# A change to a kernel

A Trainium2 kernel in Tile. Each change is traced through the code before it is run; then its result is given, and at the end why.

## The inputs

From the reference program:

~~~python
kernel_name = 'mk_adj_resnorm_d2_adj_512_b98d68'
def setup_inputs(seed: int = 0):
    np.random.seed(seed)
    _w = jnp.asarray
    def _rec_inputs():
        import jax
        import jax.numpy as jnp
        _gk = jax.random.key(seed)
        x = -0.0002928 + 1 * jax.random.normal(jax.random.fold_in(_gk, 1), (32, 512, 512), jnp.float32)
        _a = jax.random.bernoulli(jax.random.fold_in(_gk, 2), 0.0625, (512, 512))
        _a = jnp.logical_or(_a, jnp.swapaxes(_a, -1, -2))
        _a = jnp.logical_or(_a, jnp.eye(512, dtype=bool))
        _af = _a.astype(jnp.float32)
        adj = _af
        return x, adj
    x, adj = _rec_inputs()
    def _L0_gnn_setup():
        import jax, jax.numpy as jnp
        import numpy as np
        B, N, D = (4, 2048, 512)
        H, HD = (8, 64)
        key = jax.random.key(seed)
        ks = jax.random.split(key, 6)
        x = jax.random.normal(ks[0], (B, N, D), dtype=jnp.float32)
        adj = (jax.random.uniform(ks[1], (N, N)) < 0.1).astype(jnp.float32)
        adj = jnp.maximum(adj, jnp.eye(N, dtype=jnp.float32))
        s = 0.02
        Wq = jax.random.normal(ks[2], (D, H * HD), dtype=jnp.float32) * s
        Wk = jax.random.normal(ks[3], (D, H * HD), dtype=jnp.float32) * s
        Wv = jax.random.normal(ks[4], (D, H * HD), dtype=jnp.float32) * s
        bq = jnp.zeros((H * HD,), dtype=jnp.float32)
        bk = jnp.zeros((H * HD,), dtype=jnp.float32)
        bv = jnp.zeros((H * HD,), dtype=jnp.float32)
        return {'x': x, 'adj': adj, 'Wq': Wq, 'bq': bq, 'Wk': Wk, 'bk': bk, 'Wv': Wv, 'bv': bv}
    _L0_gnn_all = _L0_gnn_setup()
    _L0_gnn_in = {k: v for k, v in _L0_gnn_all.items() if k in ('Wq', 'bq', 'Wk', 'bk', 'Wv', 'bv', )}
    del _L0_gnn_all
    def _L1_gnn_setup():
        import jax, jax.numpy as jnp
        import numpy as np
        B, N, D, O = (8, 4096, 512, 512)
        key = jax.random.key(seed)
        k1, k2, k3, k4 = jax.random.split(key, 4)
        x = jax.random.normal(k1, (B, N, D), dtype=jnp.float32)
        adj = jax.random.uniform(k2, (N, N), dtype=jnp.float32)
        weight = jax.random.normal(k3, (D, O), dtype=jnp.float32) * 0.02
        bias = jax.random.normal(k4, (O,), dtype=jnp.float32) * 0.02
        return {'x': x, 'adj': adj, 'weight': weight, 'bias': bias}
    _L1_gnn_all = _L1_gnn_setup()
    _L1_gnn_in = {k: v for k, v in _L1_gnn_all.items() if k in ('weight', 'bias', )}
    del _L1_gnn_all
    return {
        "x": x,
        "adj": adj,
        "L0_gnn_Wq": _L0_gnn_in["Wq"],
        "L0_gnn_bq": _L0_gnn_in["bq"],
        "L0_gnn_Wk": _L0_gnn_in["Wk"],
        "L0_gnn_bk": _L0_gnn_in["bk"],
        "L0_gnn_Wv": _L0_gnn_in["Wv"],
        "L0_gnn_bv": _L0_gnn_in["bv"],
        "L1_gnn_weight": _L1_gnn_in["weight"],
        "L1_gnn_bias": _L1_gnn_in["bias"],
    }
~~~

## The kernel

This version passes the check below. Parts that the changes do not touch are left out, as marked.

~~~python
from contextlib import ExitStack
import concourse.bass as bass
import concourse.tile as tile
from concourse import mybir
from concourse.masks import make_identity
from concourse._compat import with_exitstack
FP = mybir.dt.float32
FR = mybir.dt.float32r
I32 = mybir.dt.int32
U8 = mybir.dt.uint8
AF = mybir.ActivationFunctionType
ALU = mybir.AluOpType
AX = mybir.AxisListType
EPS = 1e-5
NEG = -1.0e9
P = 128
HD = 64
EPSILON = 2.0 ** -12
SHRINK = 1.0 - 2.0 ** -13
SQ = 32
TURNS = 6
GROUP = 4
BOUND = 1.0e20
def load_row(nc, pool, v, name):
    t = pool.tile([P, v.shape[0]], FP, name=name)
    nc.sync.dma_start(t, bass.AP(tensor=v.tensor, offset=v.offset, ap=[[0, P], [1, v.shape[0]]]))
    return t
def load_col(nc, pool, v, name):
    t = pool.tile([P, v.shape[0] // P], FP, name=name)
    nc.sync.dma_start(t, v.rearrange("(c p) -> p c", p=P))
    return t
def load_weight(pool, w, name, queue):
    t = pool.tile([P, w.shape[0] // P, w.shape[1]], FP, name=name)
    queue.dma_start(t, w.rearrange("(c p) f -> p c f", p=P))
    return t
@with_exitstack
def general_kernel(ctx: ExitStack, tc, x, adj, Wq, bq, Wk, bk, Wv, bv, W1, b1, out):
    nc = tc.nc
    B, N, D = x.shape
    H = Wq.shape[1] // HD
    NB, DB = N // P, D // P
    root = float(HD) ** 0.5
    consts = ctx.enter_context(tc.tile_pool(name="g_consts", bufs=1))
    work = ctx.enter_context(tc.tile_pool(name="g_work", bufs=1))
    psum = ctx.enter_context(tc.tile_pool(name="g_psum", bufs=1, space=bass.MemoryType.PSUM))
    ident = consts.tile([P, P], FP, name="g_ident")
    make_identity(nc, ident)
    eps = consts.tile([P, 1], FP, name="g_eps")
# ... lines 49 to 51 left out
    wv = load_weight(consts, Wv, "g_wv", nc.scalar)
    w1 = load_weight(consts, W1, "g_w1", nc.scalar)
    bq_c = load_col(nc, consts, bq, "g_bq")
    bk_c = load_col(nc, consts, bk, "g_bk")
    bv_r = load_row(nc, consts, bv, "g_bv")
    b1_r = load_row(nc, consts, b1, "g_b1")
    adj_s = consts.tile([P, NB, N], FP, name="g_adj")
    nc.sync.dma_start(adj_s, adj.rearrange("(c p) m -> p c m", p=P))
    mask = consts.tile([P, NB, N], FP, name="g_mask")
    nc.vector.tensor_scalar(mask, adj_s, 0.0, NEG * root, op0=ALU.is_equal, op1=ALU.mult)
    def transpose(dst, src):
        for c in range(NB):
            pt = psum.tile([P, NB, P], FP, name="g_pt")
            for m in range(NB):
                nc.tensor.transpose(pt[:, m, :], src[:, c, m * P:(m + 1) * P], ident)
            nc.vector.tensor_copy(dst[:, :, c * P:(c + 1) * P], pt)
    def product(dst, left, right, bias=None, col=None):
        for r in range(NB):
            pm = psum.tile([P, N], FP, name="g_pm")
            for d in range(DB):
                nc.tensor.matmul(pm, left[:, d, r * P:(r + 1) * P], right[:, d, :],
                                 start=(d == 0), stop=(d == DB - 1))
            if bias is not None:
                nc.vector.tensor_add(dst[:, r, :], pm, bias)
            elif col is not None:
                nc.vector.tensor_scalar(dst[:, r, :], pm, col[:, r:r + 1], None, op0=ALU.add)
            else:
                nc.vector.tensor_copy(dst[:, r, :], pm)
    def norm(rows):
        stat = work.tile([P, NB, 2], FP, name="g_stat")
        for c in range(NB):
            st = work.tile([P, nc.vector.BN_STATS_DIM], FP, name="g_bnst")
            nc.vector.bn_stats(st, rows[:, c, :])
            nc.vector.bn_aggr(stat[:, c, :], st)
        rstd = work.tile([P, NB], FP, name="g_rstd")
        nc.scalar.activation(rstd, stat[:, :, 1], AF.Sqrt, bias=eps)
        nc.vector.reciprocal(rstd, rstd)
        for c in range(NB):
            nc.vector.tensor_scalar(rows[:, c, :], rows[:, c, :], stat[:, c, 0:1], rstd[:, c:c + 1],
                                    op0=ALU.subtract, op1=ALU.mult)
    adjT = consts.tile([P, NB, N], FP, name="g_adjT")
    transpose(adjT, adj_s)
    with tc.For_i(0, B, 1) as b:
        rows = work.tile([P, NB, D], FP, name="g_x")
        nc.sync.dma_start(rows, x[bass.ds(b, 1)].rearrange("o (c p) d -> p (o c) d", p=P))
        flip = work.tile([P, NB, N], FP, name="g_flip")
        transpose(flip, rows)
        q = work.tile([P, NB, N], FP, name="g_q")
        k = work.tile([P, NB, N], FP, name="g_k")
        v = work.tile([P, NB, D], FP, name="g_v")
        product(q, wq, flip, col=bq_c)
        product(k, wk, flip, col=bk_c)
        product(v, flip, wv, bias=bv_r)
        for c in range(NB):
            for h in range(H):
                lanes, hp = slice((h % 2) * HD, (h % 2 + 1) * HD), h // 2
                ps = psum.tile([P, N], FP, name="g_ps")
                nc.tensor.matmul(ps, q[lanes, hp, c * P:(c + 1) * P], k[lanes, hp, :], start=True, stop=True)
                neg = work.tile([P, N], FP, name="g_neg")
                nmax = work.tile([P, 1], FP, name="g_nmax")
                total = work.tile([P, 1], FP, name="g_sum")
                nc.vector.tensor_tensor_reduce(neg, ps, mask[:, c, :], scale=-1.0 / root, scalar=3.0e38,
                                               op0=ALU.add, op1=ALU.min, accum_out=nmax)
                e = work.tile([P, 1, N], FP, name="g_e")
                nc.scalar.activation(e[:, 0, :], neg, AF.Exp, bias=nmax, scale=-1.0, accum_out=total)
                pt = psum.tile([P, NB, P], FP, name="g_pt")
                for j in range(NB):
                    nc.tensor.transpose(pt[:, j, :], e[:, 0, j * P:(j + 1) * P], ident)
                et = work.tile([P, NB, P], FP, name="g_et")
                nc.vector.tensor_copy(et, pt)
                po = psum.tile([P, HD], FP, name="g_po")
# ... lines 123 to 126 left out
                att = work.tile([P, HD], FP, name="g_att")
                nc.vector.tensor_scalar(att, po, total, None, op0=ALU.mult)
                row = rows[:, c, h * HD:(h + 1) * HD]
                nc.vector.tensor_add(row, row, att)
        norm(rows)
        y = work.tile([P, NB, N], FP, name="g_flip")
# ... lines 133 to 135 left out
        z = work.tile([P, NB, D], FP, name="g_v")
        product(z, y, w1)
        nc.vector.tensor_add(rows, rows, z)
        norm(rows)
        nc.sync.dma_start(out[bass.ds(b, 1)].rearrange("o (c p) d -> p (o c) d", p=P), rows)
def gnn_resnorm_kernel(tc, *args):
    nc = tc.nc
    with tc.tile_pool(name="verdict", bufs=1) as keep:
        verdict = keep.tile([1, 1], I32, name="verdict")
        fast_kernel(tc, verdict, *args)
        amiss = nc.values_load(verdict[0:1, 0:1], min_val=0, max_val=1,
                               skip_runtime_bounds_check_because="it is a comparison's result, 0 or 1")
        with tc.If(amiss > 0):
            general_kernel(tc, *args)
HIGH, REST, BOTH = 0, 1, 2
@with_exitstack
def fast_kernel(ctx: ExitStack, tc, verdict, x, adj, Wq, bq, Wk, bk, Wv, bv, W1, b1, out):
    nc = tc.nc
    B, N, D = x.shape
    H = Wq.shape[1] // HD
    HP = H // 2
    NB = N // P
    DB = D // P
    assert N == 512 and D == 512 and H * HD == D and B > 3
    root = float(HD) ** 0.5
    consts = ctx.enter_context(tc.tile_pool(name="consts", bufs=1))
    work = ctx.enter_context(tc.tile_pool(name="work", bufs=2))
    psum = ctx.enter_context(tc.tile_pool(name="psum", bufs=1, space=bass.MemoryType.PSUM))
    passing = ctx.enter_context(tc.tile_pool(name="passing", bufs=2, space=bass.MemoryType.DRAM))
    ctx.enter_context(tc.manual_schedule())
    def bank(*shape):
        return psum.tile([P, *shape], FP, name="bank", tag="bank", bufs=8)
    def plain(t):
        return t.bitcast(FP)
    X, IN, TURN = {}, {}, {}
    def rows_tile(b):
        if b == B - 1:
            return work.tile([P, NB, D], FP, name="xlast", tag="wv", bufs=1)
        return work.tile([P, NB, D], FP, name="xs", bufs=2)
    def load(b):
        X[b] = rows_tile(b)
        nc.sync.dma_start(X[b], x[b].rearrange("(c p) d -> p c d", p=P))
    def load_block(b, c):
        IN[b, c] = work.tile([P, D], FP, name="xin", tag="turn", bufs=TURNS)
        (nc.scalar if c % 2 else nc.sync).dma_start(IN[b, c], x[b, c * P:(c + 1) * P, :])
    def load_squares(b, d):
        if b < B:
            IN[b, d] = work.tile([P, N // SQ, SQ], FP, name="xin", tag="turn", bufs=TURNS)
            place_squares(IN[b, d], x[b], d)
    def place_squares(t, rows, d):
        for i in range(P // SQ):
            cols = rows[:, d * P + i * SQ:d * P + (i + 1) * SQ]
            nc.sync.dma_start(t[i * SQ:(i + 1) * SQ, :, :], cols.rearrange("(j r) f -> r j f", r=SQ))
    RAW = {}
    def load_raw(which, w, m):
        if m % 2 == 0:
            RAW[which, m // 2] = work.tile([P, 2, DB, P], FP, name="e", bufs=8)
        nc.sync.dma_start(RAW[which, m // 2][:, m % 2, :, :],
                          w[:, m * P:(m + 1) * P].rearrange("(c p) f -> p c f", p=P))
    def load_halves(which, w, name, bufs):
        for i in range(2):
            RAW[which, i] = work.tile([P, 2, D], FP, name=name, bufs=bufs)
            nc.sync.dma_start(RAW[which, i], w[2 * i * P:2 * (i + 1) * P, :].rearrange("(c p) f -> p c f", p=P))
    for c in range(NB):
        load_block(0, c)
    load_raw("q", Wq, 0)
    load_raw("k", Wk, 0)
    bq_c = load_col(nc, consts, bq, "bq_c")
    bk_c = load_col(nc, consts, bk, "bk_c")
    for m in range(1, DB):
        load_raw("q", Wq, m)
        load_raw("k", Wk, m)
    last_chunk = work.tile([P, 3, DB, P], FR, name="last_chunk", tag="xs", bufs=2)
    adj_s = work.tile([P, NB, N // SQ, SQ], FP, name="xs", bufs=2)
    for c in range(NB):
        place_squares(adj_s[:, c, :, :], adj, c)
    load_halves("v", Wv, "e", 8)
    bv_r = load_row(nc, consts, bv, "bv_r")
    ident = consts.tile([P, P], FP, name="ident")
    make_identity(nc, ident)
    ones = consts.tile([P, 1], FP, name="ones")
    nc.gpsimd.memset(ones, 1.0)
    eps = consts.tile([P, 1], FP, name="eps")
    nc.gpsimd.memset(eps, EPS)
    zero = consts.tile([P, 1], FP, name="zero")
    nc.gpsimd.memset(zero, 0.0)
    watched = consts.tile([P, 2, NB, GROUP], FP, name="watched")
    nc.gpsimd.memset(watched, 0.0)
    adjT = work.tile([P, NB, N], FR, name="adjT", bufs=1)
    inexact = consts.tile([P, NB], FP, name="inexact")
    gap = consts.tile([P, NB, N], U8, name="gap")
    def adjacency(c):
        turned = TURN["adj", c] = work.tile([P, N], FP, name="turned_adj", tag="turn", bufs=TURNS)
        nc.vector.transpose(turned, adj_s[:, c, :, :].rearrange("p j f -> p (j f)"))
        nc.vector.tensor_scalar(gap[:, c, :], turned, 0.0, None, op0=ALU.is_equal)
    def keep_adjacency(c):
        nc.scalar.activation(adjT[:, c, :], TURN.pop(("adj", c)), AF.Copy)
    def load_adjacency_rows(c):
        IN["adj", c] = work.tile([P, N], FP, name="adj_rows", tag="turn", bufs=TURNS)
        nc.sync.dma_start(IN["adj", c], adj[c * P:(c + 1) * P, :])
    def look_for_low_half(c):
        rows = IN.pop(("adj", c))
        kept = work.tile([P, N], FR, name="kept", tag="turn", bufs=TURNS)
        nc.scalar.activation(kept, rows, AF.Copy)
        nc.vector.tensor_tensor(rows, rows, plain(kept), op=ALU.not_equal)
        nc.vector.tensor_reduce(inexact[:, c:c + 1], rows, axis=AX.X, op=ALU.add)
    XT, QT, KT, V = {}, {}, {}, {}
    PAIRS = GROUP // 2
    def split_high(high, a):
        nc.scalar.activation(high, a, AF.Copy, scale=EPSILON * SHRINK)
    def split_rest(rest, high, a):
        nc.vector.scalar_tensor_tensor(rest, plain(high), -1.0 / EPSILON, a, op0=ALU.mult, op1=ALU.add)
    def split_both(both, high, rest, engine=nc.gpsimd):
        engine.tensor_sub(both, plain(high), plain(rest))
    def high_of_weight(high, w):
        nc.scalar.activation(high, w, AF.Copy, scale=SHRINK / EPSILON)
    def rest_of_weight(rest, high, w):
        nc.vector.scalar_tensor_tensor(rest, w, 1.0 / EPSILON, plain(high), op0=ALU.mult, op1=ALU.subtract)
    def both_of_weight(both, high, rest):
        nc.vector.scalar_tensor_tensor(both, plain(high), -EPSILON, plain(rest), op0=ALU.mult, op1=ALU.add)
    def shrunk(w):
        temp = work.tile([P, N], FR, name="temp", tag="turn", bufs=TURNS)
        nc.scalar.activation(temp, w, AF.Copy, scale=SHRINK)
        return temp
    shared = [work.tile([P, DB, N], FR, name=f"factors{f}", bufs=1) for f in (HIGH, REST, BOTH)]
    def factors():
        return shared
    def x_transpose(c):
        if c == 0:
            XT[0] = factors()
        pt = bank(DB, P)
        for d in range(DB):
            nc.tensor.transpose(pt[:, d, :], IN[0, c][:, d * P:(d + 1) * P], ident)
        high, rest = (XT[0][f][:, :, c * P:(c + 1) * P] for f in (HIGH, REST))
        split_high(high, pt)
        split_rest(rest, high, pt)
    def x_both(c, engine):
        split_both(*(XT[0][f][:, :, c * P:(c + 1) * P] for f in (BOTH, HIGH, REST)), engine)
    def turn_squares(b, d):
        TURN[b, d] = work.tile([P, N], FP, name="turn", bufs=TURNS)
        nc.vector.transpose(TURN[b, d], IN.pop((b, d)).rearrange("p j f -> p (j f)"))
    def high_of_x(b, d):
        if d == 0:
            XT[b] = factors()
        split_high(XT[b][HIGH][:, d, :], TURN[b, d])
    def rest_of_x(b, d):
        high, rest = (XT[b][f][:, d, :] for f in (HIGH, REST))
        split_rest(rest, high, TURN.pop((b, d)))
    def both_of_x(b, d):
        split_both(*(XT[b][f][:, d, :] for f in (BOTH, HIGH, REST)))
    def turns(b):
        return [(turn_squares, b, d) for d in range(DB)] if b < B else []
    def splits_of_x(b):
        return [[(f, b, d) for d in range(DB)] if b < B else [] for f in (high_of_x, rest_of_x, both_of_x)]
    SEQUENCE = [(which, m) for m in range(DB) for which in "qk"]
    CHUNK, KEPT = {}, {}
    AHEAD = 3
    MADE = {}
    def chunk():
        return [work.tile([P, DB, P], FR, name=f"stream{f}", bufs=AHEAD) for f in (HIGH, REST, BOTH)]
    def make_chunk(n):
        which, m = SEQUENCE[n]
        if n < DB:
            made = [early[:, n, f, :, :] for f in (HIGH, REST, BOTH)]
        elif n < DB + AHEAD:
            made = chunk()
        else:
            made = [last_chunk[:, f, :, :] for f in (HIGH, REST, BOTH)]
        MADE[n] = CHUNK[0, which, m] = made
        high_of_weight(made[HIGH], RAW[which, m // 2][:, m % 2, :, :])
    def rest_of_chunk(n):
        which, m = SEQUENCE[n]
        made = MADE[n]
        rest_of_weight(made[REST], made[HIGH], RAW[which, m // 2][:, m % 2, :, :])
    def both_of_chunk(n):
        made = MADE[n]
        both_of_weight(made[BOTH], made[HIGH], made[REST])
    def finish_chunk(n):
        rest_of_chunk(n)
        both_of_chunk(n)
    def keep_chunk(n):
        which, m = SEQUENCE[n]
        kept = passing.tile([P, 3, DB, P], FP, name=f"kept_{which}{m}", bufs=1)
        KEPT[which, m] = [kept[:, f, :, :] for f in (HIGH, REST, BOTH)]
        made = MADE.pop(n)
        if DB <= n < DB + AHEAD:
            for f in (HIGH, REST, BOTH):
                nc.sync.dma_start(kept[:, f, :, :], plain(made[f]))
        else:
            nc.sync.dma_start(kept, plain(last_chunk if n >= DB else early[:, n, :, :, :]))
    def fetch_chunk(n):
        b, (which, m) = n // len(SEQUENCE), SEQUENCE[n % len(SEQUENCE)]
        if b >= B:
            return
        CHUNK[b, which, m] = chunk()
        for part, kept in zip(CHUNK[b, which, m], KEPT[which, m]):
            nc.sync.dma_start(plain(part), kept)
    def one_pass(f, pm, left, right, blocks=range(DB)):
        for d in blocks:
            nc.tensor.matmul(pm, left(f, d), right(f, d), start=(f != REST and d == 0),
                             stop=(f != HIGH and d == DB - 1))
    def three_passes(near, far, left, right):
        for f, pm in ((HIGH, near), (REST, near), (BOTH, far)):
            one_pass(f, pm, left, right)
    def finish_projection(b, which, m, near, far):
        bias, store = {"q": (bq_c, QT), "k": (bk_c, KT)}[which]
        t = store[b, m] = work.tile([P, N], FP, name=which, tag=f"{which}{m // PAIRS}", bufs=PAIRS)
        nc.scalar.activation(t, near, AF.Identity, bias=bias[:, m:m + 1], scale=1.0 + EPSILON)
        nc.vector.tensor_add(t, far, t)
    def project(b, which, m):
        n = b * len(SEQUENCE) + SEQUENCE.index((which, m))
        near, far = bank(N), bank(N)
        w, xt = CHUNK.pop((b, which, m)), XT[b]
        three_passes(near, far, lambda f, d: w[f][:, d, :], lambda f, d: xt[f][:, d, :])
        if b == 0:
            return [(finish_projection, b, which, m, near, far)]
        if (which, m) in SEQUENCE[:-AHEAD]:
            fetch_chunk(n + AHEAD)
        finish_projection(b, which, m, near, far)
    def project_first_two():
        ends = []
        xt = XT[0]
        for which, m in SEQUENCE[:2]:
            ends.append((CHUNK[0, which, m], bank(N), bank(N)))
        for f in (HIGH, REST, BOTH):
            for w, near, far in ends:
                one_pass(f, far if f == BOTH else near, lambda f, d: w[f][:, d, :], lambda f, d: xt[f][:, d, :])
        return [(finish_projection, 0, which, m, near, far) for (which, m), (w, near, far) in zip(SEQUENCE, ends)]
    def project_values(b, r):
        near, far = bank(N), bank(N)
        xt = XT[b]
        three_passes(near, far, lambda f, d: xt[f][:, d, r * P:(r + 1) * P], lambda f, d: wv[:, f, d, :])
        t = V[b, r] = work.tile([P, N], FP, name="v", bufs=NB)
        nc.vector.scalar_tensor_tensor(t, near, 1.0 + EPSILON, bv_r, op0=ALU.mult, op1=ALU.add)
        nc.vector.tensor_add(t, far, t)
    def projections(b):
        return [(project, b, which, m) for which, m in SEQUENCE] if b < B else []
    def values(b):
        return [(project_values, b, r) for r in range(NB)] if b < B else []
    STAT, RSTD, SHIFT, HIGHS, LOWS = {}, {}, {}, {}, {}
    def statistics(b, which, c):
        if b + which not in STAT:
            STAT[b + which] = work.tile([P, 2 * NB, 2], FP, name="stat", bufs=3)
            RSTD[b + which] = work.tile([P, 2 * NB], FP, name="rstd", bufs=3)
            SHIFT[b + which] = work.tile([P, 2 * NB], FP, name="shift", bufs=3)
        st = work.tile([P, nc.vector.BN_STATS_DIM], FP, name="bnst")
        nc.vector.bn_stats(st, X[b][:, c, :])
        nc.vector.bn_aggr(STAT[b + which][:, which * NB + c, :], st)
    def square_root(t, slots):
        nc.scalar.activation(RSTD[t][:, slots], STAT[t][:, slots, 1], AF.Sqrt, bias=eps)
    def invert_root(t, slots):
        rstd = RSTD[t][:, slots]
        nc.vector.reciprocal(rstd, rstd)
        for slot in range(slots.start, slots.stop):
            nc.vector.tensor_scalar(SHIFT[t][:, slot:slot + 1], STAT[t][:, slot, 0:1], RSTD[t][:, slot:slot + 1], -1.0,
                                    op0=ALU.mult, op1=ALU.mult)
    def normalise(t, slot):
        row = X[t - slot // NB][:, slot % NB, :]
        nc.scalar.activation(row, row, AF.Identity, bias=SHIFT[t][:, slot:slot + 1],
                             scale=RSTD[t][:, slot:slot + 1])
    def split(b, d):
        cols = X[b][:, :, d * P:(d + 1) * P]
        room = d // PAIRS if b == B - 2 else 0
        high = work.tile([P, NB, P], FR, name="high", tag=f"q{room}", bufs=PAIRS)
        low = work.tile([P, NB, P], FR, name="low", tag=f"k{room}", bufs=PAIRS)
        HIGHS[b, d], LOWS[b, d] = high, low
        nc.scalar.activation(high, cols, AF.Copy)
        nc.gpsimd.tensor_sub(low, cols, plain(high))
    def store(b, blocks=None):
        for c in blocks or ():
            nc.sync.dma_start(out[b, c * P:(c + 1) * P, :], X[b][:, c, :])
        if blocks is None:
            nc.sync.dma_start(out[b].rearrange("(c p) d -> p c d", p=P), X[b])
    YT = {}
    def split_y(b, d, pm, engine=nc.gpsimd):
        high, rest, both = (YT[b][f][:, d, :] for f in range(3))
        split_high(high, pm)
        split_rest(rest, high, pm)
        split_both(both, high, rest, engine)
    def aggregate(b, d):
        if d == 0:
            YT[b] = factors()
        pm = bank(N)
        parts = [part[:, m, :] for part in (HIGHS.pop((b, d)), LOWS.pop((b, d))) for m in range(NB)]
        for n, part in enumerate(parts):
            nc.tensor.matmul(pm, part, adjT[:, n % NB, :], start=(n == 0), stop=(n == 2 * NB - 1))
        if b < B - 2 and d + PAIRS < DB:
            split(b, d + PAIRS)
        split_y(b, d, pm)
    def split_rows(b, c):
        halves = work.tile([P, 2, D], FR, name="halves", tag="e", bufs=8)
        high, low = halves[:, 0, :], halves[:, 1, :]
        HIGHS[b, c], LOWS[b, c] = high, low
        row = X[b][:, c, :]
        nc.scalar.activation(high, row, AF.Copy)
        nc.gpsimd.tensor_sub(low, row, plain(high))
    def add_bias(b, c):
        nc.gpsimd.tensor_add(X[b][:, c, :], X[b][:, c, :], b1_r)
    def aggregate_rows(b, amid):
        banks = [bank(N) for _ in range(DB)]
        half = range(NB // 2), range(NB // 2, NB)
        order = [(c, d) for c in half[0] for d in range(DB)] + [(c, d) for d in range(DB) for c in half[1]]
        for c, d in order:
            for part in (HIGHS[b, c], LOWS[b, c]):
                nc.tensor.matmul(banks[d], part[:, d * P:(d + 1) * P], adjT[:, c, :],
                                 start=(c == 0 and part is HIGHS[b, c]), stop=(c == NB - 1 and part is LOWS[b, c]))
        YT[b] = factors()
        run(merge([(split_y, b, d, pm, nc.vector if d == DB - 1 else nc.gpsimd) for d, pm in enumerate(banks)], amid))
    def add_near(b, r, near):
        row = X[b][:, r, :]
        nc.vector.scalar_tensor_tensor(row, near, 1.0 + EPSILON, row, op0=ALU.mult, op1=ALU.add)
    def add_far(b, r, far):
        row = X[b][:, r, :]
        nc.vector.tensor_add(row, far, row)
    NEAR, FAR = {}, {}
    def open_banks(b):
        for table in (NEAR, FAR):
            for r in range(NB):
                table[b, r] = bank(N)
    def block(d):
        return [(r, f, range(d, d + 1)) for f in (HIGH, REST, BOTH) for r in range(NB)]
    def convolve(b, passes):
        yt = YT[b]
        for r, f, blocks in passes:
            if (b, r) not in NEAR:
                NEAR[b, r], FAR[b, r] = bank(N), bank(N)
            one_pass(f, (FAR if f == BOTH else NEAR)[b, r], lambda f, d: yt[f][:, d, r * P:(r + 1) * P],
                     lambda f, d: w1[:, f, d, :], blocks)
    def add_row(b, r):
        add_near(b, r, NEAR.pop((b, r)))
        add_far(b, r, FAR.pop((b, r)))
    def whole(r):
        return [(r, f, range(DB)) for f in (HIGH, REST, BOTH)]
    most, end = range(DB - 1), range(DB - 1, DB)
    FIRST_TWO = [(0, HIGH, most), (1, HIGH, most), (0, HIGH, end), (0, REST, range(DB)), (1, HIGH, end),
                 (0, BOTH, range(DB)), (1, REST, range(DB)), (1, BOTH, range(DB))]
    def aggregation(b):
        return [[(f, b, d) for d in range(DB)] if b >= 0 else [] for f in (split, aggregate)]
    E, ES, OUT, AT, ROWS, PART, INVERSE, TURNED, PASSED = ({} for _ in range(9))
    def scores(b, g):
        later = []
        for hp in range(g * PAIRS, (g + 1) * PAIRS):
            for j in range(NB):
                e = E[b, hp, j] = work.tile([P, 2, N], FP, name="e", bufs=8)
# ... lines 480 to 484 left out
                for s in range(2):
                    nc.vector.scalar_tensor_tensor(e[:, s, :], gap[:, j, :], NEG * root, ps[s],
                                                   op0=ALU.mult, op1=ALU.add)
                nc.scalar.activation(e, e, AF.Exp, scale=1.0 / root)
            added = [(add_exponentials, b, hp, j) for j in range(1, NB)]
            if hp % PAIRS:
                later = added
            else:
                run(added)
        return later
    def add_exponentials(b, hp, j):
        if j == 1:
            ES[b, hp] = work.tile([P, 2, N], FP, name="es", bufs=PAIRS)
        nc.gpsimd.tensor_add(ES[b, hp], ES[b, hp] if j > 1 else E[b, hp, 0], E[b, hp, j])
    def attend(b, hp):
        po = bank(N)
        for j in range(NB):
            e = E.pop((b, hp, j))
            for s in range(2):
                h = 2 * hp + s
                nc.tensor.matmul(po[s * HD:(s + 1) * HD, :], V[b, j][:, h * HD:(h + 1) * HD], e[:, s, :],
                                 start=(j == 0), stop=(j == NB - 1))
        OUT[b, hp] = po
    def turn_out(b, hp):
        po = OUT.pop((b, hp))
        at = AT[b, hp] = work.tile([P, N], FP, name="attT")
        if b == B - 1:
            nc.scalar.activation(at, po, AF.Copy)
            return
        nc.vector.transpose(at, po)
        TURNED[b, hp] = passing.tile([P, N], FP, name="turned")
        nc.sync.dma_start(TURNED[b, hp], at)
    def fetch_rows(b, hp):
        rows = ROWS[b, hp] = work.tile([P, NB, P], FP, name="rows")
        turned = TURNED.pop((b, hp)).rearrange("(i r) (c j f) -> j r c i f", r=SQ, c=NB, f=SQ)
        for j in range(P // SQ):
            nc.sync.dma_start(rows[j * SQ:(j + 1) * SQ, :, :].rearrange("p c (i f) -> p c i f", f=SQ), turned[j])
    def fold_squares(b, hp):
        if hp % PAIRS == 0:
            PART[b, hp // PAIRS] = work.tile([P, P // SQ, NB, GROUP], FP, name="part", bufs=2)
        part = PART[b, hp // PAIRS]
        es = ES.pop((b, hp))
        squares = [work.tile([P, N], FP, name="square", tag="turn", bufs=TURNS) for _ in range(2)]
        for s in range(2):
            nc.vector.transpose(squares[s], es[:, s, :])
        for s in range(2):
            nc.vector.tensor_reduce(part[:, :, :, 2 * (hp % PAIRS) + s].rearrange("p i c -> p c i"),
                                    squares[s].rearrange("p (c i f) -> p c i f", c=NB, f=SQ), axis=AX.X,
                                    op=ALU.add)
    def pass_parts(b, g):
        PASSED[b, g] = passing.tile([P, P // SQ, NB * GROUP], FP, name="passed")
        nc.sync.dma_start(PASSED[b, g], PART[b, g].rearrange("p i c h -> p i (c h)"))
    def fetch_parts(b, g):
        part = PART[b, g].rearrange("p a c h -> p a (c h)")
        passed = PASSED.pop((b, g)).rearrange("(a r) i x -> i r a x", r=SQ)
        for i in range(P // SQ):
            nc.sync.dma_start(part[i * SQ:(i + 1) * SQ, :, :], passed[i])
    def add_up(b, g):
        both = work.tile([P, 2, NB, GROUP], FP, name="inverse")
        total, inverse = both[:, 0, :, :], both[:, 1, :, :]
        nc.vector.tensor_reduce(total, PART.pop((b, g)).rearrange("p a c h -> p c h a"), axis=AX.X, op=ALU.add)
        nc.vector.reciprocal(inverse, total)
        nc.gpsimd.tensor_add(watched, watched, both)
        INVERSE[b, g] = inverse
    def inverse_of(b, hp):
        first = 2 * hp % GROUP
        return INVERSE[b, 2 * hp // GROUP][:, :, first:first + 2]
    def scale_rows(b, hp):
        rows, inverse = ROWS[b, hp], inverse_of(b, hp)
        for c in range(NB):
            for s in range(2):
                part = rows[:, c, s * HD:(s + 1) * HD]
                nc.scalar.activation(part, part, AF.Identity, bias=zero, scale=inverse[:, c, s:s + 1])
    def add_rows(b, hp):
        cols = X[b][:, :, hp * P:(hp + 1) * P]
        nc.gpsimd.tensor_add(cols, cols, ROWS.pop((b, hp)))
    def turn_back(b, hp):
        pt = OUT[b, hp] = bank(NB, 2, HD)
        for c in range(NB):
            nc.tensor.transpose(pt[:, c, :, :], AT[b, hp][:, c * P:(c + 1) * P], ident)
    def scale_last(b, hp):
        pt = OUT[b, hp]
        nc.vector.tensor_mul(pt, pt, inverse_of(b, hp)[:, :, :, None].to_broadcast([P, NB, 2, HD]))
    def add_last(b, hp):
        pt = OUT.pop((b, hp))
        cols = X[b][:, :, hp * P:(hp + 1) * P]
        nc.vector.tensor_add(cols, pt.rearrange("p c s d -> p c (s d)"), cols)
    def last_residual(b, hp):
        scale_last(b, hp)
        add_last(b, hp)
    seen = consts.tile([P, 3], FP, name="seen")
    well = consts.tile([P, 4], FP, name="well")
    def gather_guards():
        nc.vector.tensor_reduce(seen[:, 0:2], watched.rearrange("p k c h -> p k (c h)"), axis=AX.X, op=ALU.add)
        nc.vector.tensor_reduce(seen[:, 2:3], inexact, axis=AX.X, op=ALU.add)
    def judge():
        nc.vector.tensor_scalar(well[:, 0:2], seen[:, 0:2], BOUND, None, op0=ALU.is_le)
        nc.vector.tensor_scalar(well[:, 2:3], seen[:, 2:3], 0.0, None, op0=ALU.is_equal)
        nc.vector.tensor_reduce(well[:, 3:4], well[:, 0:3], axis=AX.X, op=ALU.min)
    def run(units):
        for unit in units:
            unit[0](*unit[1:])
    still = work.tile([P, N], FP, name="attT")[:, 0:P]
    nc.vector.memset(still, 0.0)
    pm = bank(P)
    def stay_warm(times):
        for _ in range(times):
            nc.tensor.matmul(pm, still, still, start=True, stop=True)
    early = work.tile([P, DB, 3, DB, P], FR, name="early", tag="w1", bufs=1)
    stay_warm(7)
    for c in range(NB):
        x_transpose(c)
        if c < 2:
            x_both(c, nc.gpsimd)
        stay_warm(1)
    for n in range(2):
        make_chunk(n)
        rest_of_chunk(n)
    stay_warm(2)
    for c in range(2, NB):
        x_both(c, nc.gpsimd if c == 2 else nc.vector)
    both_of_chunk(0)
    both_of_chunk(1)
    def load_last_weight():
        RAW["w1"] = work.tile([P, DB, D], FP, name="xs", bufs=2)
        nc.sync.dma_start(RAW["w1"], W1.rearrange("(c p) f -> p c f", p=P))
    def values_weight(d):
        return RAW["v", d // 2][:, d % 2, :]
    def split_last_weight():
        w = RAW["w1"]
        for d in range(DB):
            nc.scalar.activation(w[:, d, :], w[:, d, :], AF.Copy, scale=1.0 / EPSILON)
            nc.scalar.activation(w1[:, HIGH, d, :], w[:, d, :], AF.Copy, scale=SHRINK)
            nc.gpsimd.tensor_sub(w1[:, REST, d, :], w[:, d, :], plain(w1[:, HIGH, d, :]))
        for d in range(DB):
            nc.scalar.activation(w[:, d, :], plain(w1[:, HIGH, d, :]), AF.Copy, scale=EPSILON)
            nc.gpsimd.tensor_sub(w1[:, BOTH, d, :], plain(w1[:, REST, d, :]), w[:, d, :])
    def norm(t, which):
        if t - which < 0:
            return []
        lo, hi = which * NB, (which + 1) * NB
        return [(square_root, t, slice(lo, hi)), (invert_root, t, slice(lo, hi))] + [
            (normalise, t, slot) for slot in range(lo, hi)]
    def folds(b, g):
        return [(fold_squares, b, hp) for hp in range(g * PAIRS, (g + 1) * PAIRS)]
    def survey(b, which=1):
        return [(statistics, b, which, c) for c in range(NB)] if b >= 0 else []
    def residuals(b, g):
        return [[(f, b, hp) for hp in range(g * PAIRS, (g + 1) * PAIRS)] for f in (scale_rows, add_rows)]
    def biases(b):
        return [(add_bias, b, c) for c in range(NB)] if b >= 0 else []
    def merge(units, behind):
        merged = []
        for k in range(max(len(units), len(behind))):
            merged += units[k:k + 1] + (behind[k] if k < len(behind) else [])
        return merged
    def take_scores(b, g):
        run(scores(b, g))
    def iteration(b):
# ... lines 644 to 652 left out
        looking = 2 <= b < 2 + NB
        look = [(look_for_low_half, b - 2)] if looking else []
        sooner, later = AFTER.pop(b - 1, ([], []))
        attend(b, 0)
# ... lines 657 to 659 left out
        turn_out(b, 0)
        run(old[2:] + [(store, b - 2)] if b > 1 else sooner)
        attend(b, 1)
        turn_out(b, 1)
# ... lines 664 to 670 left out
        elif b == 1:
            roots = slice(0, NB)
            run(survey(0, 0))
            run(merge(units[:4], [waiting + [(square_root, b - 1, roots), (add_up, b, 0), (invert_root, b - 1, roots)],
                                  folded[:1], [], young[2:] + scaled]))
        else:
            run(waiting)
        attend(b, 2)
# ... lines 679 to 691 left out
        run(added + later + folded[1:])
        run(merge(units[4:], [[(pass_parts, b, 1), (fetch_parts, b, 1)] + (young[2:] if b > 1 else []), look, [(fold_squares, b + 1, 0)], splits[:2]]))
        units = values(b + 1)
        chunks = [(fetch_chunk, (b + 2) * len(SEQUENCE) + n) for n in range(AHEAD)]
        if 0 < b < B - 2:
            run(chunks)
            squares += [(fetch_rows, b, 2), (fetch_rows, b, 3), (pass_parts, b + 1, 0), (fetch_parts, b + 1, 0)]
        else:
            squares += [(fetch_rows, b, 2), (fetch_rows, b, 3), (pass_parts, b + 1, 0)] + chunks
        run(merge(units, [[(add_up, b, 1)], [(fold_squares, b + 1, 1)] + squares, later_scaled if b == B - 2 else [],
                          turned[:1] + (later_added if b == B - 2 else [])]))
        if b == B - 2:
            load(B - 1)
        if b == 0:
            split_last_weight()
        run(merge(gathered, [[unit] for unit in turned[1:]]))
        fresh, seen, shift = survey(b, 0), survey(b - 1), biases(b - 1)
        high, rest, both = divided
# ... lines 710 to 734 left out
    AFTER = {}
# ... lines 736 to 753 left out
        attend(b, 2)
        turn_out(b, 2)
        attend(b, 3)
        turn_out(b, 3)
        turn_back(b, 2)
        run(folds(b, 1)[1:] + [(pass_parts, b, 1), (fetch_parts, b, 1)] + survey(b - 2)[NB // 2:])
        elder = norm(b - 1, 1)
        run(merge(gathered, [[(turn_back, b, 3)] + elder[:1], elder[1:2], [(add_up, b, 1), (scale_last, b, 2)],
                             [(add_last, b, 2), (last_residual, b, 3)] + elder[2:] + [(store, b - 2)] + shift]))
    ends = project_first_two()
    for n in (2, 3):
        make_chunk(n)
        finish_chunk(n)
    for n in (2, 3, 4):
        make_chunk(n + 2)
        run(ends)
        finish_chunk(n + 2)
        ends = project(0, *SEQUENCE[n])
    make_chunk(7)
    adjacency(0)
    run(ends)
    finish_chunk(7)
    ends = project(0, *SEQUENCE[5])
    adjacency(1)
    run(ends)
    wv = work.tile([P, 3, DB, N], FR, name="wv", bufs=1)
    for d in range(DB):
        high_of_weight(wv[:, HIGH, d, :], values_weight(d))
    ends = project(0, *SEQUENCE[6])
    adjacency(2)
    adjacency(3)
    run(ends)
    for c in range(NB - 1):
        keep_adjacency(c)
    ends = project(0, *SEQUENCE[7])
    for d in range(DB):
        rest_of_weight(wv[:, REST, d, :], wv[:, HIGH, d, :], values_weight(d))
    run(ends)
    keep_adjacency(NB - 1)
    temps = [shrunk(values_weight(d)) for d in range(DB)]
    for d in reversed(range(DB)):
        nc.gpsimd.tensor_sub(wv[:, BOTH, d, :], plain(wv[:, REST, d, :]), plain(temps[d]))
    for n in range(AHEAD):
        keep_chunk(n)
    for d in range(2):
        load_squares(1, d)
    for n in range(AHEAD, DB + 1):
        keep_chunk(n)
    for d in range(2, DB):
        load_squares(1, d)
    for n in range(DB + 1, len(SEQUENCE)):
        keep_chunk(n)
    for n in range(AHEAD):
        fetch_chunk(len(SEQUENCE) + n)
    w1 = work.tile([P, 3, DB, N], FR, name="w1", bufs=1)
    b1_r = load_row(nc, consts, b1, "b1_r")
    take_scores(0, 0)
    load_last_weight()
    run(merge(values(0), [[unit] for unit in turns(1)]))
    high, rest, both = splits_of_x(1)
# ... lines 814 to 839 left out
    for table, name, shape in ((STAT, "stat", (2 * NB, 2)), (RSTD, "rstd", (2 * NB,)), (SHIFT, "shift", (2 * NB,))):
        table[t + 1] = work.tile([P, *shape], FP, name=name, bufs=3)
    add_near(t, 0, NEAR.pop((t, 0)))
    for r in range(NB):
# ... lines 844 to 853 left out
        if r == NB - 2:
            nc.vector.tensor_scalar(verdict, pm[0:1, 0:1], P - 0.5, None, op0=ALU.is_lt)
    sides = [X[t][:, NB - 1, side * D // 2:(side + 1) * D // 2] for side in range(2)]
    nc.vector.tensor_scalar(sides[0], sides[0], STAT[t + 1][:, slot.start, 0:1], RSTD[t + 1][:, slot],
                            op0=ALU.subtract, op1=ALU.mult)
    nc.scalar.activation(sides[1], sides[1], AF.Identity, bias=SHIFT[t + 1][:, slot], scale=RSTD[t + 1][:, slot])
    for side, engine in enumerate((nc.sync, nc.scalar)):
        engine.dma_start(out[t, (NB - 1) * P:, side * D // 2:(side + 1) * D // 2], sides[side])
_INS = ["x", "adj", "L0_gnn_Wq", "L0_gnn_bq", "L0_gnn_Wk", "L0_gnn_bk", "L0_gnn_Wv", "L0_gnn_bv",
        "L1_gnn_weight", "L1_gnn_bias"]
def kernel(**inputs):
# ... lines 865 to 869 left out
    for name in _INS:
        a = np.ascontiguousarray(inputs[name])
        arrays[f"in_{name}_dram"] = a
        args.append(nc.dram_tensor(f"in_{name}_dram", a.shape, mybir.dt.from_np(a.dtype), kind="ExternalInput").ap())
    shape = arrays["in_x_dram"].shape
    args.append(nc.dram_tensor("out_dram", shape, FP, kind="ExternalOutput").ap())
# ... lines 876 to 880 left out
~~~

## The check

Each version is built for the chip and then run in the instruction-level simulator with its race detector on. The run must end, and the outputs must be finite and agree with the reference within bounds. A version can fail by a data race, a semaphore race, a deadlock, NaN or inf, wrong values, a read of memory that it has not written, or a refusal by the build. The simulator fills memory that was never written with NaN and refuses most reads of bytes that still belong to an earlier tile. Tile gives a tile its slot at its first write; tiles of one tag take their slots in the order in which the code first writes them, while other ready work may be reordered; a deadlock over slots is found when the kernel is built.

## Change 1, to the kernel above

~~~diff
--- before.py
+++ after.py
@@ -198,18 +198,18 @@
             nc.sync.dma_start(RAW[which, i], w[2 * i * P:2 * (i + 1) * P, :].rearrange("(c p) f -> p c f", p=P))
     for c in range(NB):
         load_block(0, c)
-    load_raw("q", Wq, 0)
-    load_raw("k", Wk, 0)
-    bq_c = load_col(nc, consts, bq, "bq_c")
-    bk_c = load_col(nc, consts, bk, "bk_c")
-    for m in range(1, DB):
+    for m in range(DB):
         load_raw("q", Wq, m)
         load_raw("k", Wk, m)
+        if m == 1:
+            bq_c = load_col(nc, consts, bq, "bq_c")
+            bk_c = load_col(nc, consts, bk, "bk_c")
     last_chunk = work.tile([P, 3, DB, P], FR, name="last_chunk", tag="xs", bufs=2)
     adj_s = work.tile([P, NB, N // SQ, SQ], FP, name="xs", bufs=2)
     for c in range(NB):
         place_squares(adj_s[:, c, :, :], adj, c)
-    load_halves("v", Wv, "e", 8)
+        if c == 1:
+            load_halves("v", Wv, "e", 8)
     bv_r = load_row(nc, consts, bv, "bv_r")
     ident = consts.tile([P, P], FP, name="ident")
     make_identity(nc, ident)
@@ -247,16 +247,15 @@
         nc.vector.scalar_tensor_tensor(rest, plain(high), -1.0 / EPSILON, a, op0=ALU.mult, op1=ALU.add)
     def split_both(both, high, rest, engine=nc.gpsimd):
         engine.tensor_sub(both, plain(high), plain(rest))
-    def high_of_weight(high, w):
-        nc.scalar.activation(high, w, AF.Copy, scale=SHRINK / EPSILON)
+    def high_of_weight(high, w, engine=nc.scalar):
+        if engine is nc.vector:
+            engine.tensor_scalar(high, w, SHRINK / EPSILON, None, op0=ALU.mult)
+        else:
+            engine.activation(high, w, AF.Copy, scale=SHRINK / EPSILON)
     def rest_of_weight(rest, high, w):
         nc.vector.scalar_tensor_tensor(rest, w, 1.0 / EPSILON, plain(high), op0=ALU.mult, op1=ALU.subtract)
     def both_of_weight(both, high, rest):
         nc.vector.scalar_tensor_tensor(both, plain(high), -EPSILON, plain(rest), op0=ALU.mult, op1=ALU.add)
-    def shrunk(w):
-        temp = work.tile([P, N], FR, name="temp", tag="turn", bufs=TURNS)
-        nc.scalar.activation(temp, w, AF.Copy, scale=SHRINK)
-        return temp
     shared = [work.tile([P, DB, N], FR, name=f"factors{f}", bufs=1) for f in (HIGH, REST, BOTH)]
     def factors():
         return shared
@@ -293,7 +292,7 @@
     MADE = {}
     def chunk():
         return [work.tile([P, DB, P], FR, name=f"stream{f}", bufs=AHEAD) for f in (HIGH, REST, BOTH)]
-    def make_chunk(n):
+    def make_chunk(n, engine=nc.scalar):
         which, m = SEQUENCE[n]
         if n < DB:
             made = [early[:, n, f, :, :] for f in (HIGH, REST, BOTH)]
@@ -302,7 +301,7 @@
         else:
             made = [last_chunk[:, f, :, :] for f in (HIGH, REST, BOTH)]
         MADE[n] = CHUNK[0, which, m] = made
-        high_of_weight(made[HIGH], RAW[which, m // 2][:, m % 2, :, :])
+        high_of_weight(made[HIGH], RAW[which, m // 2][:, m % 2, :, :], engine)
     def rest_of_chunk(n):
         which, m = SEQUENCE[n]
         made = MADE[n]
@@ -352,14 +351,16 @@
         if (which, m) in SEQUENCE[:-AHEAD]:
             fetch_chunk(n + AHEAD)
         finish_projection(b, which, m, near, far)
-    def project_first_two():
+    def project_first_four():
         ends = []
         xt = XT[0]
-        for which, m in SEQUENCE[:2]:
+        for which, m in SEQUENCE[:DB]:
             ends.append((CHUNK[0, which, m], bank(N), bank(N)))
-        for f in (HIGH, REST, BOTH):
-            for w, near, far in ends:
-                one_pass(f, far if f == BOTH else near, lambda f, d: w[f][:, d, :], lambda f, d: xt[f][:, d, :])
+        for parts, some in (((HIGH,), ends), ((REST, BOTH), ends[:2]), ((REST,), ends[2:3]), ((BOTH,), ends[2:3]),
+                            ((REST,), ends[3:]), ((BOTH,), ends[3:])):
+            for f in parts:
+                for w, near, far in some:
+                    one_pass(f, far if f == BOTH else near, lambda f, d: w[f][:, d, :], lambda f, d: xt[f][:, d, :])
         return [(finish_projection, 0, which, m, near, far) for (which, m), (w, near, far) in zip(SEQUENCE, ends)]
     def project_values(b, r):
         near, far = bank(N), bank(N)
@@ -594,31 +595,33 @@
     stay_warm(7)
     for c in range(NB):
         x_transpose(c)
-        if c < 2:
-            x_both(c, nc.gpsimd)
+        x_both(c, nc.gpsimd)
         stay_warm(1)
+        if c == 1:
+            make_chunk(0, nc.vector)
+    for n in range(1, DB):
+        make_chunk(n)
+    stay_warm(2)
     for n in range(2):
-        make_chunk(n)
         rest_of_chunk(n)
-    stay_warm(2)
-    for c in range(2, NB):
-        x_both(c, nc.gpsimd if c == 2 else nc.vector)
-    both_of_chunk(0)
-    both_of_chunk(1)
+    for n in range(2):
+        both_of_chunk(n)
     def load_last_weight():
         RAW["w1"] = work.tile([P, DB, D], FP, name="xs", bufs=2)
         nc.sync.dma_start(RAW["w1"], W1.rearrange("(c p) f -> p c f", p=P))
     def values_weight(d):
         return RAW["v", d // 2][:, d % 2, :]
+    def split_in_place(parts, w, d):
+        nc.scalar.activation(w, w, AF.Copy, scale=1.0 / EPSILON)
+        nc.scalar.activation(parts[:, HIGH, d, :], w, AF.Copy, scale=SHRINK)
+        nc.gpsimd.tensor_sub(parts[:, REST, d, :], w, plain(parts[:, HIGH, d, :]))
+    def both_in_place(parts, w, d):
+        nc.scalar.activation(w, plain(parts[:, HIGH, d, :]), AF.Copy, scale=EPSILON)
+        nc.gpsimd.tensor_sub(parts[:, BOTH, d, :], plain(parts[:, REST, d, :]), w)
     def split_last_weight():
-        w = RAW["w1"]
-        for d in range(DB):
-            nc.scalar.activation(w[:, d, :], w[:, d, :], AF.Copy, scale=1.0 / EPSILON)
-            nc.scalar.activation(w1[:, HIGH, d, :], w[:, d, :], AF.Copy, scale=SHRINK)
-            nc.gpsimd.tensor_sub(w1[:, REST, d, :], w[:, d, :], plain(w1[:, HIGH, d, :]))
-        for d in range(DB):
-            nc.scalar.activation(w[:, d, :], plain(w1[:, HIGH, d, :]), AF.Copy, scale=EPSILON)
-            nc.gpsimd.tensor_sub(w1[:, BOTH, d, :], plain(w1[:, REST, d, :]), w[:, d, :])
+        for step in (split_in_place, both_in_place):
+            for d in range(DB):
+                step(w1, RAW["w1"][:, d, :], d)
     def norm(t, which):
         if t - which < 0:
             return []
@@ -760,39 +763,43 @@
         elder = norm(b - 1, 1)
         run(merge(gathered, [[(turn_back, b, 3)] + elder[:1], elder[1:2], [(add_up, b, 1), (scale_last, b, 2)],
                              [(add_last, b, 2), (last_residual, b, 3)] + elder[2:] + [(store, b - 2)] + shift]))
-    ends = project_first_two()
+    ends = project_first_four()
     for n in (2, 3):
+        finish_chunk(n)
+    for n in (4, 5):
         make_chunk(n)
-        finish_chunk(n)
-    for n in (2, 3, 4):
-        make_chunk(n + 2)
-        run(ends)
-        finish_chunk(n + 2)
-        ends = project(0, *SEQUENCE[n])
+        run(ends[:1])
+        ends = ends[1:]
+    finish_chunk(4)
+    make_chunk(6)
+    run(ends[:1])
+    finish_chunk(5)
     make_chunk(7)
+    run(ends[1:])
     adjacency(0)
+    finish_chunk(6)
+    ends = project(0, *SEQUENCE[4])
+    wv = work.tile([P, 3, DB, N], FR, name="wv", bufs=1)
     run(ends)
     finish_chunk(7)
+    for d in range(2):
+        split_in_place(wv, values_weight(d), d)
     ends = project(0, *SEQUENCE[5])
-    adjacency(1)
     run(ends)
-    wv = work.tile([P, 3, DB, N], FR, name="wv", bufs=1)
-    for d in range(DB):
-        high_of_weight(wv[:, HIGH, d, :], values_weight(d))
+    for c in range(1, 3):
+        adjacency(c)
+    for d in range(2, DB):
+        split_in_place(wv, values_weight(d), d)
     ends = project(0, *SEQUENCE[6])
-    adjacency(2)
+    run(ends)
     adjacency(3)
-    run(ends)
     for c in range(NB - 1):
         keep_adjacency(c)
     ends = project(0, *SEQUENCE[7])
-    for d in range(DB):
-        rest_of_weight(wv[:, REST, d, :], wv[:, HIGH, d, :], values_weight(d))
     run(ends)
     keep_adjacency(NB - 1)
-    temps = [shrunk(values_weight(d)) for d in range(DB)]
-    for d in reversed(range(DB)):
-        nc.gpsimd.tensor_sub(wv[:, BOTH, d, :], plain(wv[:, REST, d, :]), plain(temps[d]))
+    for d in range(DB):
+        both_in_place(wv, values_weight(d), d)
     for n in range(AHEAD):
         keep_chunk(n)
     for d in range(2):
~~~

### Trace

1. Hunks in order.
- Loads: `bq_c`, `bk_c` move behind `m == 1`; `load_halves("v")` moves between adjacency squares 1 and 2; tag `e` (bufs 8), tag `xs`.
- `high_of_weight` gains a VectorE form writing float32r; `shrunk` (tag `turn`) is removed.
- `make_chunk` passes `engine`.
- `project_first_four` opens 8 `bank` tiles (bufs 8) and reorders passes.
- Prologue: `x_both` all on GpSimd, chunk 0 at `c == 1`, chunks 1 to 3 before `stay_warm(2)`.
- `split_in_place`, `both_in_place` factor the W1 split.
- Tail: chunks 4 to 7, `adjacency`, `wv` reordered; `wv` built in place on `RAW["v"]`.

2. Loads. Tag `e` first writes remain q0, k0, q1, k1, v0, v1: six of eight slots. `bq_c` and `bk_c` are bound at `m == 1`, before `finish_projection` reads them. `adj_s` takes one `xs` slot at its first square, `last_chunk` the other at `make_chunk(7)`. No load waits for a slot, so the new order blocks no queue.

3. Chunk writers. `SEQUENCE` is q0, k0, q1, k1, q2, k2, q3, k3. Chunks 0 to 3 live in `early[:, n]`, 4 to 6 in `stream` tiles (bufs 3, three tiles per tag), 7 in `last_chunk`.
- HIGH: `make_chunk(0, nc.vector)`, then 1 to 3, then 4, 5, 6, 7, each once.
- REST and BOTH: 0 and 1 in the prologue loops; 2 to 7 by `finish_chunk`.
- `finish_chunk(4)` precedes `project(4)`, 5 precedes `project(5)`, `finish_chunk(6)` precedes `project(6)`, `finish_chunk(7)` precedes `project(7)`. These four are written before they are read.

4. Chunks 2 and 3: who writes REST and BOTH before the first read? The tail reads:
`ends = project_first_four()`
`for n in (2, 3): finish_chunk(n)`
Inside `project_first_four` the groups run as follows.
- `((HIGH,), ends)` reads `early[:, 0:4, HIGH]`, all written by `make_chunk`.
- `((REST, BOTH), ends[:2])` reads chunks 0 and 1, written by `for n in range(2): rest_of_chunk(n)` and `both_of_chunk(n)`.
- `((REST,), ends[2:3])` calls `one_pass(REST, near, lambda f, d: w[f][:, d, :], ...)` with `w = CHUNK[0, "q", 1]`, so the stationary operand is `early[:, 2, REST, d, :]`.

The only writer of `early[:, 2, REST]` is `rest_of_chunk(2)`. The prologue loop covers n = 0 and 1 only. `finish_chunk(2)` is traced after `project_first_four` returns. The lambda is evaluated inside `one_pass` at once, so the matmuls are traced before the write. Dependencies follow trace order: the matmul has no earlier writer of these bytes, and the later `scalar_tensor_tensor` is ordered behind it as a write after read. The read of unwritten bytes is therefore certain on every schedule. The same holds for `early[:, 2, BOTH]`, `early[:, 3, REST]` and `early[:, 3, BOTH]`: four regions of 4 × 128 × 4 = 2048 bytes per partition.

5. What do those bytes hold? `early` has `tag="w1", bufs=1` and is the first tile of that tag; `w1` follows much later. The pools are kept open together by the `ExitStack`, so no earlier tile used the slot. The bytes were never written and hold the simulator's NaN fill. The tile itself is live, since its HIGH parts were written. The refusal for bytes of an earlier tile does not apply on these facts; the matmul takes NaN weights.

6. Following the NaN. With every element of the weight block NaN, the REST pass adds NaN into `near` of q1 and k1, and the BOTH pass writes NaN into `far`. `finish_projection` stores `t = far + (near·(1+EPSILON) + bias)` as `QT[0, 1]`, `KT[0, 1]`: head pair 1 of batch 0 is NaN. The score matmuls in `scores` are left out; the printed lines take `ps[s]` into `e` and through `Exp`. From there `ES`, `total`, `inverse` and `watched` carry the NaN. In `judge`, `is_le` against `BOUND` on a NaN gives 0 if the comparison is IEEE, which would set `verdict` and run `general_kernel`, rewriting `out`; the lines between `well` and `verdict` are left out. The check counts NaN on the way, and the NaN operand is met long before the verdict. Batches 1 to 31 are unaffected: `keep_chunk(2)` and `keep_chunk(3)` run after `finish_chunk`.

7. PSUM slots: can eight banks at once deadlock at build? Before the call the tag holds `pm` of `stay_warm` and four `pt`, all with their last accessors traced earlier (`stay_warm(2)`, `split_rest`). First writes are near0 to near3, far0, far1, far2, far3. Three slots are unused and five free up as `pm` and the `pt` are released, which depends on no later matmul: 8 for 8. The next `bank`, in `project(4)`, needs two releases; `run(ends[:1])` three times over and `run(ends[1:])` trace all four `finish_projection` calls before it. After two pops `ends` holds chunks 2 and 3, so each end is finished once. No cycle forms.

8. Accumulation flags. `start=(f != REST and d == 0)`: each `near` opens with HIGH at d = 0 and closes with REST at d = 3; each `far` is one BOTH group. Each [128, 512] fp32 tile is a whole 2 KiB bank. The Trainium skill, "PSUM — Partial Sum Buffer", states that a first matmul clears the written-bits of its own bank only, so interleaved groups in separate banks leave each other intact.

9. q/k and turn slots. Tags `q0`, `k0` (bufs 2) take m = 0, 1; `q1`, `k1` take m = 2, 3, as before. Tag `turn` (bufs 6): the four `xin` are released after `x_transpose`; four `turned_adj` are live until `keep_adjacency`; the four `temp` tiles are gone, which lowers the demand.

10. `wv` values. With s = w/EPSILON: HIGH = round(s·SHRINK), REST = round(s − HIGH), BOTH = REST − EPSILON·HIGH. This equals `both_of_weight`, `-EPSILON·high + rest`. Scaling by 2^12 and 2^-12 is exact in fp32. `split_in_place` covers d = 0, 1 then 2, 3, and `both_in_place` overwrites `w` only after the REST subtraction, a write after read that Tile orders. All operands are in SBUF, legal for GpSimd. `wv` is complete before `values(0)`.

11. New engine forms. `engine.tensor_scalar(high, w, SHRINK / EPSILON, None, op0=ALU.mult)` has one SBUF input [128, 4, 128] starting at partition 0 and an immediate; its neighbours on VectorE are `split_rest` calls on other tiles. `x_both` on GpSimd reads `XT[0]` HIGH and REST in SBUF on the same partitions it writes, after `split_rest` of the same `c`. The W1 split keeps its instructions and order.

12. Weighing. The build should find no slot cycle and no illegal operand. One fault is certain: `((REST,), ends[2:3])` reads `early[:, 2, REST]` before `finish_chunk(2)` writes it. It is ordered, so it is no race. The first event is a read of never-written memory; the second is the NaN it yields in `near` and in q1, k1. The bytes belong to no earlier tile, so the simulator is expected to supply its NaN fill and to stop on the non-finite matmul operand or result, which reports as NaN on the way. A report as an unwritten read is the close alternative, and a rescue by `general_kernel` is a small chance.

Verdict before the run: it produces NaN or inf (chance of passing: 8 in 100).

### Result

The version read memory that it had not written, or went out of bounds.

~~~text
RuntimeError: Attempt to read data for sbuf tensor early_144 (id: 36) accessed memory that's uninitialized
~~~

## Trying a fix

Step 4 already found this fault. The message's sbuf tensor early_144 (id: 36) is likely the tile early, whose REST and BOTH parts of chunks 2 and 3 step 4 names. The repair must trace finish_chunk for both before project_first_four; the pass order stays.

~~~diff
--- before.py
+++ after.py
@@ -764,7 +764,7 @@
         run(merge(gathered, [[(turn_back, b, 3)] + elder[:1], elder[1:2], [(add_up, b, 1), (scale_last, b, 2)],
                              [(add_last, b, 2), (last_residual, b, 3)] + elder[2:] + [(store, b - 2)] + shift]))
-    ends = project_first_four()
     for n in (2, 3):
         finish_chunk(n)
+    ends = project_first_four()
     for n in (4, 5):
         make_chunk(n)
~~~

All twelve parts of chunks 0 to 3 are then written before the matmuls that read them, and Tile adds the waits. The order within VectorE and within TensorE is unchanged, and finish_chunk needs no PSUM, so the count of eight banks stays as it was. The remaining risk is a fault that the early stop hid, in the eight-bank opening, the in-place wv split or the left-out lines; steps 7 to 10 find none. Chance of passing: 88 in 100.

The patched version passed the check.

The run confirms that the early reads were the fault and that nothing else failed the check; the patched version was not run on a chip. The patch cures the fault: each read follows its write. It gives up no part of the change, and the order within each engine stays. The try's "must trace finish_chunk for both before project_first_four" is too strict. Calling `finish_chunk(2)` and `finish_chunk(3)` inside `project_first_four`, ahead of the `ends[2:3]` group, would also put each write before its read (not run).

## Why change 1 failed

Dependencies follow trace order: a read traced before the only write of its bytes has no writer to wait for, and the write queues behind it. `project_first_four` traces its matmuls at once.

In the earlier kernel, `project_first_two` read chunks 0 and 1 only, and `finish_chunk` for 2 and 3 preceded their `project` calls.

A chip would multiply leftover SBUF bytes into `QT[0, 1]` and `KT[0, 1]`. The guards in `judge` catch that only if a sum fails `is_le` against `BOUND` (not run; the lines that lead from `well` to `verdict` are left out).

The trace in hindsight. The trace reached the right cause and foresaw failure, but forecast the wrong report: NaN on the way, where the run stopped at the unwritten read. Step 4 decided the case.

Step 5 is false in "the matmul takes NaN weights": the read was refused. Step 12 is false in "reports as NaN on the way": the report is an uninitialized read, the event that step 12 itself put first in time but kept only as the alternative report. Step 6 followed a path that was not run and leaned on left-out lines of `scores` and the verdict.

The first result rules out a rescue by `general_kernel`. The patched version's pass supports steps 7 to 11 in the simulator only. The trace named no second fault, and the run showed none.

To carry over. When a change widens or moves the reads of a tile filled part by part, list the writer of each part and check that it is traced before the first read of that part. A read of an unwritten part of a live tile was reported here as an uninitialized read, not as NaN.
